# A change to a kernel

A Trainium2 kernel in Tile for eight cores. Each change is traced through the code before it is run; then its result is given, and at the end why.

## The kernel

This version passes the check below. Parts that the changes do not touch are left out, as marked.

~~~python
import math
import concourse.bass as bass
from concourse import mybir
BF = mybir.dt.bfloat16
F32 = mybir.dt.float32
ALU = mybir.AluOpType
ACT = mybir.ActivationFunctionType
AX = mybir.AxisListType
CORES = ("core_a", "core_b", "hbm")
GROUPS = [list(range(8))]
def input_shard_spec():
    return {
        "L0_attn_a_x": (CORES, None, None),
        "L0_ffn_w1_w": (CORES, None),
        "L0_ffn_w2_w": (CORES, None),
        "L0_ffn_h1_w": (CORES, None),
        "L0_ffn_h2_w": (CORES, None),
        "L0_ffn_w3_w": (None, CORES),
        "L0_ffn_w1_s": (CORES,),
        "L0_ffn_w2_s": (CORES,),
        "L0_ffn_h1_s": (CORES,),
        "L0_ffn_h2_s": (CORES,),
    }
class K:
    pass
def bc(ap, shape):
    return ap.to_broadcast(shape)
def kernel(tc, ins, outs):
    nc = tc.nc
    with (
        tc.tile_pool(name="const", bufs=1) as cp,
        tc.tile_pool(name="work", bufs=2) as wp,
        tc.tile_pool(name="ps", bufs=1, space=bass.MemoryType.PSUM) as pp,
    ):
        _body(tc, nc, ins, outs, cp, wp, pp)
def _body(tc, nc, ins, outs, cp, wp, pp):
    V, S, G, T = nc.vector, nc.scalar, nc.gpsimd, nc.tensor
    I = {k.replace("L0_", ""): v[tuple(slice(None) for _ in v.shape)] for k, v in ins.items()}
    BANKS = {"ffn": 3, "A0": 1, "B0": 1, "A1": 1, "B1": 1, "s": 1}
    def ps(tag, name):
        return pp.tile([128, 512], F32, tag=tag, bufs=BANKS[tag], name=name)
    def tps(tag, name):
        return pp.tile([128, 8, 128], BF, tag=tag, bufs=BANKS[tag], name=name)
    S.preload_act_table_set("natural_log_exp_and_others")
    x_bf = cp.tile([128, 4, 256], BF, name="x_bf")
    nc.sync.dma_start(out=x_bf[:], in_=I["attn_a_x"].rearrange("b (c p) d -> p (b c) d", p=128))
    win = cp.tile([128, 2, 1160], BF, name="win")
    nc.scalar.dma_start(out=win[:], in_=I["attn_a_W_in"].rearrange("(k p) n -> p k n", p=128))
    wn = {}
    for nm, cols in (("w1", 256), ("w2", 256), ("h1", 1024), ("h2", 1024)):
        wn[nm] = wp.tile([128, cols], BF, name="n_" + nm, tag="Off") if cols == 1024 else cp.tile([128, cols], BF, name="n_" + nm)
        nc.sync.dma_start(out=wn[nm][:], in_=I["ffn_" + nm + "_w"])
        wn[nm + "s"] = cp.tile([128, 1], BF, name="s_" + nm)
        nc.sync.dma_start(out=wn[nm + "s"][:], in_=I["ffn_" + nm + "_s"].rearrange("(p o) -> p o", o=1))
    wn["w3"] = cp.tile([128, 2, 128], BF, name="n_w3")
    nc.sync.dma_start(out=wn["w3"][:], in_=I["ffn_w3_w"].rearrange("(m p) i -> p m i", p=128))
    wn["w3s"] = cp.tile([128, 2], BF, name="s_w3")
    nc.sync.dma_start(out=wn["w3s"][:], in_=I["ffn_w3_s"].rearrange("(m p) -> p m", p=128))
    alog = cp.tile([128, 8], BF, name="alog")
    nc.scalar.dma_start(out=alog[:], in_=I["attn_a_A_log"].partition_broadcast(128))
    dtb = cp.tile([128, 8], BF, name="dtb")
    nc.scalar.dma_start(out=dtb[:], in_=I["attn_a_dt_bias"].partition_broadcast(128))
    dsk = cp.tile([128, 8], BF, name="dsk")
    nc.sync.dma_start(out=dsk[:], in_=I["attn_a_D_skip"].partition_broadcast(128))
    wout_n = wp.tile([128, 4, 256], BF, name="wout_n", tag="Tb")
    nc.sync.dma_start(out=wout_n[:], in_=I["attn_a_W_out"].rearrange("(k p) n -> p k n", p=128))
    nw = cp.tile([128, 4], BF, name="nw")
    nc.sync.dma_start(out=nw[:], in_=I["attn_a_norm_weight"].rearrange("(k p) -> p k", p=128))
    wqkv = cp.tile([128, 2, 776], BF, name="wqkv")
    for lo, hi, nm in ((0, 256, "Wk"), (256, 264, "Wb"), (264, 520, "Wv"), (520, 776, "Wq")):
        nc.sync.dma_start(out=wqkv[:, :, lo:hi], in_=I["attn_b_" + nm].rearrange("(k p) n -> p k n", p=128))
    lnw = cp.tile([128, 256], BF, name="lnw")
    nc.sync.dma_start(out=lnw[:], in_=I["attn_b_ln_w"].partition_broadcast(128))
    lnb = cp.tile([128, 256], BF, name="lnb")
    nc.sync.dma_start(out=lnb[:], in_=I["attn_b_ln_b"].partition_broadcast(128))
    epsb = cp.tile([128, 1], F32, name="epsb")
    G.memset(epsb[:], 1e-5)
    ident = cp.tile([128, 128], BF, name="ident")
    G.memset(ident[:], 0.0)
    G.affine_select(out=ident[:], in_=ident[:], pattern=[[-1, 128]], compare_op=ALU.not_equal, fill=1.0, base=0, channel_multiplier=1)
    ones32 = cp.tile([128, 128], F32, name="ones32")
    G.memset(ones32[:], 1.0)
    utri = cp.tile([128, 128], F32, name="utri")
    G.affine_select(out=utri[:], in_=ones32[:], pattern=[[1, 128]], compare_op=ALU.is_ge, fill=0.0, base=0, channel_multiplier=-1)
    s3 = cp.tile([96, 32], BF, name="s3")
    G.memset(s3[:], 0.0)
    for m in range(3):
        G.affine_select(out=s3[:], in_=s3[:], pattern=[[-1, 32]], compare_op=ALU.not_equal, fill=1.0, base=-32 * m, channel_multiplier=1)
    sel = cp.tile([96, 32, 128], BF, name="sel")
    G.tensor_copy(out=sel[:, 0:16], in_=bc(s3[:, 0:16].unsqueeze(2), [96, 16, 128]))
    freq = cp.tile([128, 16], F32, name="freq")
    for i in range(16):
        V.memset(freq[:, i:i + 1], float(10000.0 ** (-i / 16.0) / (2 * math.pi)))
    hpi = cp.tile([128, 1], F32, name="hpi")
    V.memset(hpi[:], 1.5707960)
    mhalf = cp.tile([128, 16], F32, name="mhalf")
    V.memset(mhalf[:], -0.5)
    maskneg = cp.tile([128, 128], BF, name="maskneg")
    G.memset(maskneg[:], 0.0)
    G.affine_select(out=maskneg[:], in_=maskneg[:], pattern=[[1, 128]], compare_op=ALU.is_ge, fill=-1e30, base=0, channel_multiplier=-1)
    def rstd_of(var_ap, name, stream, scale=1.0):
        t = wp.tile([128, 1], F32, name="ve_" + name, tag="ve_" + stream)
        V.tensor_scalar(out=t[:], in0=var_ap, scalar1=scale, scalar2=1e-5, op0=ALU.mult, op1=ALU.add)
        r = wp.tile([128, 1], F32, name="rs_" + name, tag="rs_" + stream)
        G.tensor_tensor(out=r[:], in0=t[:], in1=mhalf[:, 0:1], op=ALU.pow)
        return r
    def ln_stats(src, name, stream):
        st = wp.tile([128, 6], F32, name="st_" + name, tag="st_" + stream)
        V.bn_stats(out=st[:], in_=src)
        mv = wp.tile([128, 2], F32, name="mv_" + name, tag="mv_" + stream)
        V.bn_aggr(out=mv[:], in_=st[:])
        return mv, rstd_of(mv[:, 1:2], name, stream)
    def norm_T(src, mean, r, name, stream, tag, pool=None):
        xn = wp.tile([128, 256], BF, name="xn_" + name, tag="xn_" + stream)
        V.tensor_scalar(out=xn[:], in0=src, scalar1=mean, scalar2=r, op0=ALU.subtract, op1=ALU.mult)
        p = tps(tag, "trp_" + name)
        for k in range(2):
            T.transpose(p[:, k, :], xn[:, k * 128:(k + 1) * 128], ident[:])
        if pool is not None:
            xT = pool.tile([128, 2, 128], BF, name="xT_" + name)
        else:
            xT = wp.tile([128, 2, 128], BF, name="xT_" + name, tag="xT_" + stream)
        S.copy(out=xT[:], in_=p[:, 0:2, :])
        return xT
    def ln_T(src, name, stream, tag):
        mv, r = ln_stats(src, name, stream)
        return norm_T(src, mv[:, 0:1], r[:], name, stream, tag)
    mva = cp.tile([128, 4, 2], F32, name="mva")
    for c in range(4):
        st = wp.tile([128, 6], F32, name=f"st_a{c}", tag="st_a")
        V.bn_stats(out=st[:], in_=x_bf[:, c, :])
        V.bn_aggr(out=mva[:, c, :], in_=st[:])
    every = {}
    nblk = {"w1": 2, "w2": 2, "h1": 8, "h2": 8, "w3": 2}
    mine = {n: wp.tile([128, b * 128], BF, name="mine_" + n, tag="NT") if b == 8 else cp.tile([128, b * 128], BF, name="mine_" + n) for n, b in (("w12", 4), ("h1", 8), ("h2", 8), ("w3", 2))}
    for n, b in (("w12", 4), ("h1", 8), ("h2", 8), ("w3", 2)):
        every[n] = cp.tile([128, 8, b * 128], BF, name="ev_" + n)
    sf = {}
    def prep_weights():
        for nm, dst, off, tag in (("w1", "w12", 0, "A1"), ("w2", "w12", 2, "A1"), ("h1", "h1", 0, "B1"), ("h2", "h2", 0, "A1"), ("w3", "w3", 0, "B1")):
            sf[nm] = cp.tile([128, 2 if nm == "w3" else 1], F32, name="sf_" + nm)
            V.tensor_scalar_mul(out=sf[nm][:], in0=wn[nm + "s"][:], scalar1=0.5 if nm == "w2" else 1.0)
            src = wn[nm]
            if nm == "w3":
                for m in range(2):
                    V.tensor_scalar_mul(out=src[:, m, :], in0=src[:, m, :], scalar1=sf[nm][:, m:m + 1])
            else:
                V.tensor_scalar_mul(out=src[:], in0=src[:], scalar1=sf[nm][:])
            p = tps(tag, "wt_" + nm)
            nb = nblk[nm]
            for j in range(nb):
                s_ = src[:, j, :] if nm == "w3" else src[:, j * 128:(j + 1) * 128]
                T.transpose(p[:, j, :], s_, ident[:])
            V.tensor_copy(out=mine[dst][:, off * 128:(off + nb) * 128], in_=p[:, 0:nb, :].rearrange("p a b -> p (a b)"))
        with tc.collective(replica_groups=GROUPS, shared_outs=[every[n][:] for n in ("w12", "h1", "h2", "w3")], sems=4) as cc:
            for i, n in enumerate(("w12", "h1", "h2", "w3")):
                cc.remote_dma_broadcast_einops(every[n][:], mine[n][:], remote_sem=cc.sems[i], repeat="R p f -> S p R f")
            for i, n in enumerate(("w12", "h1", "h2", "w3")):
                cc.wait_inc(cc.sems[i], 16, acquire=[every[n][:]])
    sz = cp.tile([128, 4, 512], BF, name="sz")
    L = cp.tile([128, 4, 2, 4, 128], BF, name="L")
    with tc.manual_schedule(engines={mybir.EngineType.Activation}):
        lnv = cp.tile([128, 4], F32, name="lnv")
        ra = cp.tile([128, 4], F32, name="ra")
        S.activation(out=lnv[:], in_=mva[:, :, 1], func=ACT.Ln, bias=epsb[:])
        S.activation(out=ra[:], in_=lnv[:], func=ACT.Exp, scale=-0.5)
        xT = [norm_T(x_bf[:, c, :], mva[:, c, 0:1], ra[:, c:c + 1], f"a{c}", "a", "ffn", pool=cp) for c in range(4)]
        bcs = cp.tile([128, 4, 128], BF, name="bcs")
        dtu = cp.tile([128, 4, 8], F32, name="dtu")
        bcps = []
        for c in range(4):
            p = ps(("A0", "B0", "s", "A0")[c], f"bcp{c}")
            for k in range(2):
                T.matmul(p[:, 0:136], xT[c][:, k, :], win[:, k, 1024:1160], start=(k == 0), stop=(k == 1))
            V.tensor_tensor(out=dtu[:, c, :], in0=p[:, 128:136], in1=dtb[:], op=ALU.add)
            V.tensor_copy(out=bcs[:, c, :], in_=p[:, 0:128])
        av = cp.tile([128, 8], F32, name="av")
        S.activation(out=av[:], in_=alog[:], func=ACT.Exp)
        dt = cp.tile([128, 4, 8], F32, name="dt")
        sp = cp.tile([128, 32], F32, name="sp")
        dtu_f = dtu[:].rearrange("p c h -> p (c h)")
        dt_f = dt[:].rearrange("p c h -> p (c h)")
        V.scalar_tensor_tensor(out=sp[:], in0=dtu_f, scalar=-1.0, in1=dtu_f, op0=ALU.mult, op1=ALU.min)
        S.activation(out=sp[:], in_=sp[:], func=ACT.Exp)
        S.activation(out=sp[:], in_=sp[:], func=ACT.Ln, bias=1.0)
        V.scalar_tensor_tensor(out=dt_f, in0=dtu_f, scalar=0.0, in1=sp[:], op0=ALU.max, op1=ALU.add)
        adt = cp.tile([128, 4, 8], F32, name="adt")
        V.tensor_tensor(out=adt[:], in0=dt[:], in1=bc(av[:].unsqueeze(1), [128, 4, 8]), op=ALU.mult)
        dpre = cp.tile([128, 4, 8], F32, name="dpre")
        V.memset(dpre[:, 0, :], 0.0)
# ... lines 191 to 193 left out
        cum = ps("s", "cum")
        T.matmul(cum[:, 0:32], utri[:], adt_f, start=True, stop=True)
        T.matmul(cum[:, 64:96], ones32[:], adt_f, start=True, stop=True)
        T.matmul(cum[:, 32:64], utri[:], dt_f, start=True, stop=False)
        T.matmul(cum[:, 32:64], ones32[:], dpre[:].rearrange("p c h -> p (c h)"), start=False, stop=True)
        cums = cp.tile([128, 96], F32, name="cums")
        V.tensor_copy(out=cums[:], in_=cum[:, 0:96])
        tl, th, tt = cums[:, 0:32], cums[:, 32:64], cums[:, 64:96]
        tsp = cp.tile([128, 96], BF, name="tsp")
        tr1 = cp.tile([128, 32], F32, name="tr1")
        V.tensor_copy(out=tsp[:, 0:32], in_=tl)
        V.tensor_tensor(out=tr1[:], in0=tl, in1=tsp[:, 0:32], op=ALU.subtract)
        V.tensor_copy(out=tsp[:, 32:64], in_=tr1[:])
        V.tensor_tensor(out=tsp[:, 64:96], in0=tr1[:], in1=tsp[:, 32:64], op=ALU.subtract)
        tpp = tps("s", "tpp")
        T.transpose(tpp[:96, 0, :], tsp[:], ident[:])
        TT = cp.tile([96, 128], BF, name="TT")
        TN = cp.tile([96, 128], BF, name="TN")
        V.tensor_copy(out=TT[:], in_=tpp[:96, 0, :])
        V.tensor_scalar_mul(out=TN[:], in0=tpp[:96, 0, :], scalar1=-1.0)
        edec = cp.tile([128, 32], F32, name="edec")
        S.activation(out=edec[:], in_=tl, func=ACT.Exp, scale=-1.0)
        wdec_i = cp.tile([128, 32], F32, name="wdec_i")
        G.tensor_tensor(out=wdec_i[:], in0=tl, in1=tt, op=ALU.subtract)
        etot = cp.tile([128, 32], F32, name="etot")
        S.activation(out=etot[:], in_=tt, func=ACT.Exp, scale=-1.0)
        wdec = cp.tile([128, 32], F32, name="wdec")
        S.activation(out=wdec[:], in_=wdec_i[:], func=ACT.Exp)
        ang = wp.tile([128, 32, 16], F32, name="ang", tag="PT")
        V.tensor_tensor(out=ang[:], in0=bc(th.unsqueeze(2), [128, 32, 16]), in1=bc(freq[:].unsqueeze(1), [128, 32, 16]), op=ALU.mult)
        MAGIC = 12582912.0
        rnd = wp.tile([128, 32, 16], F32, name="rnd", tag="PT")
        rnc = wp.tile([128, 32, 16], F32, name="rnc", tag="rnc", bufs=1)
        fs = wp.tile([128, 32, 16], F32, name="fs", tag="A16")
        fc = wp.tile([128, 32, 16], F32, name="fc", tag="A16")
        G.tensor_scalar(out=rnc[:], in0=ang[:], scalar1=0.25, scalar2=MAGIC, op0=ALU.add, op1=ALU.add)
        G.tensor_scalar(out=rnc[:], in0=rnc[:], scalar1=-MAGIC, scalar2=None, op0=ALU.add)
        V.tensor_scalar(out=rnd[:], in0=ang[:], scalar1=MAGIC, scalar2=None, op0=ALU.add)
        V.scalar_tensor_tensor(out=fs[:], in0=rnd[:], scalar=-MAGIC, in1=ang[:], op0=ALU.add, op1=ALU.subtract)
        V.tensor_tensor(out=fc[:], in0=rnc[:], in1=ang[:], op=ALU.subtract)
        etp = cp.tile([128, 4, 4], F32, name="etp")
        etv = etot[:].rearrange("p (c a two) -> p c a two", c=4, two=2)
        G.tensor_copy(out=etp[0:64], in_=etv[0:64, :, :, 0])
        G.tensor_copy(out=etp[64:128], in_=etv[64:128, :, :, 1])
        rv = cp.tile([128, 4, 2, 2, 16], BF, name="rv")
        rw = cp.tile([128, 4, 2, 2, 16], BF, name="rw")
        bcv = bcs[:].rearrange("p c (q n) -> p (c q) n", q=2)[:, :, 0:32].rearrange("p cq (i e) -> p cq i e", e=2)
        rvf = rv[:].rearrange("p c q e i -> p (c q) e i")
        rwf = rw[:].rearrange("p c q e i -> p (c q) e i")
        G.tensor_copy(out=rvf[:, :, 0, :], in_=bcv[:, :, :, 0])
        G.tensor_copy(out=rvf[:, :, 1, :], in_=bcv[:, :, :, 1])
        G.tensor_copy(out=rwf[:, :, 0, :], in_=bcv[:, :, :, 1])
        G.tensor_scalar_mul(out=rwf[:, :, 1, :], in0=bcv[:, :, :, 0], scalar1=-1.0)
        G.tensor_copy(out=sel[:, 16:32], in_=bc(s3[:, 16:32].unsqueeze(2), [96, 16, 128]))
        prep_weights()
        for c in range(4):
            for par in range(2):
                lp = ps("ffn", f"lp{c}{par}")
                for hp in range(4):
                    q = c * 8 + hp * 2 + par
                    T.matmul(lp[:, hp * 128:(hp + 1) * 128], sel[:, q, :], TN[:], start=(hp == 0), stop=False)
                selv = sel[:, c * 8:(c + 1) * 8, :].rearrange("p (a two) t -> p a two t", two=2)[:, :, par, :]
                T.matmul(lp[:], TT[:], selv, start=False, stop=False)
                T.matmul(lp[:], ident[:], bc(maskneg[:].unsqueeze(1), [128, 4, 128]), start=False, stop=True)
                S.activation(out=L[:, c, par].rearrange("p a t -> p (a t)"), in_=lp[:], func=ACT.Exp)
        cosd = cp.tile([128, 32, 16], BF, name="cosd")
        sind = cp.tile([128, 32, 16], BF, name="sind")
        S.preload_act_table_set("silu_and_others")
        S.activation(out=sind[:], in_=fs[:], func=ACT.Sin, scale=-6.283185)
        S.activation(out=cosd[:], in_=fc[:], func=ACT.Sin, scale=-6.283185, bias=hpi[:])
        for c in range(4):
            p = ps("ffn", f"zp{c}")
            for k in range(2):
                T.matmul(p[:], xT[c][:, k, :], win[:, k, 0:512], start=(k == 0), stop=(k == 1))
            S.activation(out=sz[:, c, :], in_=p[:], func=ACT.Silu)
    onesb = cp.tile([128, 128], BF, name="onesb")
    G.memset(onesb[:], 1.0)
    negb = cp.tile([128, 128], BF, name="negb")
    G.memset(negb[:], -1.0)
    nwf = cp.tile([128, 4], F32, name="nwf")
    G.tensor_copy(out=nwf[:], in_=nw[:])
    dskx = cp.tile([128, 8, 64], BF, name="dskx")
    G.tensor_copy(out=dskx[:], in_=bc(dsk[:].unsqueeze(2), [128, 8, 64]))
    wout = cp.tile([128, 4, 256], BF, name="wout")
    for k in range(4):
        V.tensor_scalar_mul(out=wout[:, k, :], in0=wout_n[:, k, :], scalar1=nwf[:, k:k + 1])
    Sst = cp.tile([128, 4, 64], F32, name="Sst")
    Sbd = cp.tile([128, 4, 128], BF, name="Sbd")
    G.memset(Sbd[:], 0.0)
    res = cp.tile([128, 4, 256], F32, name="res")
    def mamba(c):
        A, B = f"A{c % 2}", f"B{c % 2}"
# ... lines 286 to 288 left out
        xdt = wp.tile([128, 8, 64], BF, name=f"xdt{c}", tag="xdt")
        xpv = xp[:].rearrange("p (h n) -> p h n", h=8)
        V.tensor_tensor(out=xdt[:], in0=xpv, in1=bc(dt[:, c, :].unsqueeze(2), [128, 8, 64]), op=ALU.mult)
        xsk = wp.tile([128, 8, 64], BF, name=f"xsk{c}", tag="xsk")
        V.tensor_tensor(out=xsk[:], in0=xpv, in1=dskx[:], op=ALU.mult)
        br = wp.tile([128, 2, 8, 64], BF, name=f"br{c}", tag="br")
        cc_ = bc(cosd[:, c * 8:(c + 1) * 8].unsqueeze(2), [128, 8, 2, 16])
        ss_ = bc(sind[:, c * 8:(c + 1) * 8].unsqueeze(2), [128, 8, 2, 16])
        t1 = wp.tile([128, 2, 8, 2, 16], BF, name=f"t1{c}", tag="t1")
        t2 = wp.tile([128, 2, 8, 2, 16], BF, name=f"t2{c}", tag="t2")
# ... lines 299 to 306 left out
        bT = wp.tile([128, 2, 4, 128], BF, name=f"bT{c}", tag="bT")
        (V.tensor_copy if c == 0 else S.copy)(out=bT[:].rearrange("p q a t -> p (q a) t"), in_=tp[:])
        M = wp.tile([128, 2, 4, 128], BF, name=f"M{c}", tag="M")
        scp = [ps((A, B)[par], f"sc{c}{par}") for par in range(2)]
        for hp in range(4):
# ... lines 312 to 314 left out
        for par in range(2):
            V.tensor_tensor(out=M[:, par].rearrange("p a t -> p (a t)"), in0=scp[par][:], in1=L[:, c, par].rearrange("p a t -> p (a t)"), op=ALU.mult)
        if c > 0:
            cd = wp.tile([128, 8, 64], BF, name=f"cd{c}", tag="cd")
# ... lines 319 to 322 left out
            cdT = wp.tile([128, 4, 128], BF, name=f"cdT{c}", tag="cdT")
# ... lines 324 to 331 left out
        if c < 3:
            xw = wp.tile([128, 8, 64], BF, name=f"xw{c}", tag="xw")
# ... lines 334 to 348 left out
        g = wp.tile([128, 512], BF, name=f"g{c}", tag="g")
        V.tensor_tensor(out=g[:], in0=yp[:], in1=sz[:, c, :], op=ALU.mult)
        g2 = wp.tile([128, 512], BF, name=f"g2{c}", tag="ot")
        ssq = wp.tile([128, 1], F32, name=f"ssq{c}", tag="ssq")
        S.activation(out=g2[:], in_=g[:], func=ACT.Square, accum_out=ssq[:])
# ... lines 354 to 357 left out
        gT = wp.tile([128, 4, 128], BF, name=f"gT{c}", tag="gT")
        S.copy(out=gT[:], in_=tp3[:, 0:4, :])
# ... lines 360 to 362 left out
        V.scalar_tensor_tensor(out=res[:, c, :], in0=op[:, 0:256], scalar=rr[:], in1=x_bf[:, c, :], op0=ALU.mult, op1=ALU.add)
    mP = cp.tile([128, 128], BF, name="mP")
    G.affine_select(out=mP[:], in_=onesb[:], pattern=[[1, 128]], compare_op=ALU.is_ge, fill=0.0, base=0, channel_multiplier=-1)
    blk = cp.tile([128, 128], BF, name="blk")
    G.affine_select(out=blk[:], in_=onesb[:], pattern=[[-16, 8], [0, 16]], compare_op=ALU.is_ge, fill=0.0, base=0, channel_multiplier=1)
    G.affine_select(out=blk[:], in_=blk[:], pattern=[[16, 8], [0, 16]], compare_op=ALU.is_ge, fill=0.0, base=15, channel_multiplier=-1)
    mA16 = cp.tile([128, 128], BF, name="mA16")
    G.affine_select(out=mA16[:], in_=negb[:], pattern=[[-16, 8], [0, 16]], compare_op=ALU.is_ge, fill=0.0, base=0, channel_multiplier=1)
    G.affine_select(out=mA16[:], in_=mA16[:], pattern=[[16, 8], [0, 16]], compare_op=ALU.is_ge, fill=0.0, base=15, channel_multiplier=-1)
    G.affine_select(out=mA16[:], in_=mA16[:], pattern=[[-1, 128]], compare_op=ALU.is_gt, fill=0.0, base=0, channel_multiplier=1)
    mOff = cp.tile([128, 128], BF, name="mOff")
    G.affine_select(out=mOff[:], in_=negb[:], pattern=[[-16, 8], [0, 16]], compare_op=ALU.is_ge, fill=0.0, base=-16, channel_multiplier=1)
    bd32 = cp.tile([128, 128], BF, name="bd32")
    G.affine_select(out=bd32[:], in_=onesb[:], pattern=[[-32, 4], [0, 32]], compare_op=ALU.is_ge, fill=0.0, base=0, channel_multiplier=1)
    G.affine_select(out=bd32[:], in_=bd32[:], pattern=[[32, 4], [0, 32]], compare_op=ALU.is_ge, fill=0.0, base=31, channel_multiplier=-1)
    i16 = cp.tile([128, 16], F32, name="i16")
    V.tensor_reduce(out=i16[:], in_=ident[:].rearrange("p (b j) -> p j b", b=8), axis=AX.X, op=ALU.add)
    i16b = cp.tile([128, 8, 16], BF, name="i16b")
    V.tensor_copy(out=i16b[:], in_=bc(i16[:].unsqueeze(1), [128, 8, 16]))
    dexp = cp.tile([128, 8], F32, name="dexp")
    G.memset(dexp[:], -0.5)
    e12, eh1, eh2, ew3 = (every[n] for n in ("w12", "h1", "h2", "w3"))
    def ffn(c, it, dst):
        nT = ln_T(res[:, c, :], f"f{it}{c}", "f", "ffn")
        h1T = wp.tile([128, 8, 128], BF, name=f"h1T{it}{c}", tag="h1T", bufs=3)
        for mg in range(2):
            pa, pb = ps("ffn", f"fa{it}{c}{mg}"), ps("ffn", f"fb{it}{c}{mg}")
            for w, p in ((0, pa), (1, pb)):
                for m in range(4):
                    for k in range(2):
                        T.matmul(p[:, m * 128:(m + 1) * 128], e12[:, mg * 4 + m, (w * 2 + k) * 128:(w * 2 + k + 1) * 128], nT[:, k, :], start=(k == 0), stop=(k == 1))
            th_ = wp.tile([128, 512], BF, name=f"th{it}{c}{mg}", tag="th")
            S.activation(out=th_[:], in_=pa[:], func=ACT.Tanh, scale=0.5)
            u = wp.tile([128, 512], BF, name=f"u{it}{c}{mg}", tag="u")
            V.scalar_tensor_tensor(out=u[:], in0=th_[:], scalar=1.0, in1=pa[:], op0=ALU.add, op1=ALU.mult)
            V.tensor_tensor(out=h1T[:, mg * 4:mg * 4 + 4, :].rearrange("p m t -> p (m t)"), in0=u[:], in1=pb[:], op=ALU.mult)
        cur = h1T
        for li, ew in enumerate((eh1, eh2)):
            nxt = wp.tile([128, 8, 128], BF, name=f"h{li}{it}{c}", tag=f"hT{li}")
            for mg in range(2):
                p = ps("ffn", f"fc{li}{it}{c}{mg}")
                for m in range(4):
                    for k in range(8):
                        T.matmul(p[:, m * 128:(m + 1) * 128], ew[:, mg * 4 + m, k * 128:(k + 1) * 128], cur[:, k, :], start=(k == 0), stop=(k == 7))
                S.activation(out=nxt[:, mg * 4:mg * 4 + 4, :].rearrange("p m t -> p (m t)"), in_=p[:], func=ACT.Gelu)
            cur = nxt
        p = ps("ffn", f"fd{it}{c}")
        for k in range(8):
            T.matmul(p[:, 0:256], cur[:, k, :], ew3[:, k, :], start=(k == 0), stop=(k == 7))
        V.tensor_add(out=dst, in0=p[:, 0:256], in1=res[:, c, :])
    DS = cp.tile([128, 2, 128], F32, name="DS")
    DSb = cp.tile([128, 2, 128], BF, name="DSb")
    def delta(c):
        A, B = f"A{c % 2}", f"B{c % 2}"
        xT2 = ln_T(res[:, c, :], f"d{c}", "d", A)
        kqp = ps(B, f"kqp{c}")
        for g in range(2):
            for w, col in ((0, 0), (1, 520)):
                for k in range(2):
                    T.matmul(kqp[:, (g * 2 + w) * 128:(g * 2 + w + 1) * 128], wqkv[:, k, col + g * 128:col + (g + 1) * 128], xT2[:, k, :],
                             start=(k == 0), stop=(k == 1))
        kb = ps(A, f"kb{c}")
        for k in range(2):
            T.matmul(kb[:, 0:264], xT2[:, k, :], wqkv[:, k, 0:264], start=(k == 0), stop=(k == 1))
        kq = wp.tile([128, 2, 2, 128], BF, name=f"kq{c}", tag="kq")
        S.copy(out=kq[:].rearrange("p g w t -> p (g w t)"), in_=kqp[:])
        k2 = wp.tile([128, 256], F32, name=f"k2{c}", tag="ot")
        S.activation(out=k2[:], in_=kb[:, 0:256], func=ACT.Square)
        tb = wp.tile([128, 8], F32, name=f"tb{c}", tag="tb")
        S.activation(out=tb[:], in_=kb[:, 256:264], func=ACT.Tanh, scale=0.5)
        kt = wp.tile([128, 256], BF, name=f"kt{c}", tag="kt")
        S.copy(out=kt[:], in_=kb[:, 0:256])
# ... lines 435 to 437 left out
        ksq = wp.tile([128, 8], F32, name=f"ksq{c}", tag="ksq")
        V.tensor_reduce(out=ksq[:], in_=k2[:].rearrange("p (h d) -> p h d", h=8), axis=AX.X, op=ALU.add)
        V.tensor_scalar(out=ksq[:], in0=ksq[:], scalar1=1e-24, scalar2=None, op0=ALU.max)
        bet = wp.tile([128, 8], F32, name=f"bet{c}", tag="bet")
        V.tensor_scalar(out=bet[:], in0=tb[:], scalar1=0.5, scalar2=0.5, op0=ALU.mult, op1=ALU.add)
        gam = wp.tile([128, 8], F32, name=f"gam{c}", tag="gam")
        V.reciprocal(out=gam[:], in_=ksq[:])
        V.tensor_tensor(out=gam[:], in0=gam[:], in1=bet[:], op=ALU.mult)
        rn = wp.tile([128, 8], F32, name=f"rn{c}", tag="rn")
        G.tensor_tensor(out=rn[:], in0=ksq[:], in1=dexp[:], op=ALU.pow)
        bn = wp.tile([128, 8], F32, name=f"bn{c}", tag="bn")
        V.scalar_tensor_tensor(out=bn[:], in0=rn[:], scalar=0.5, in1=bet[:], op0=ALU.mult, op1=ALU.mult)
        PT = wp.tile([128, 8, 128], BF, name=f"PT{c}", tag="PT")
        A16 = wp.tile([128, 8, 128], BF, name=f"A16{c}", tag="A16")
        Off = wp.tile([128, 8, 128], BF, name=f"Off{c}", tag="Off")
        hv = lambda t, r: t[:].rearrange("p (g r) t -> p g r t", g=2)[:, :, r, :]
        for r0 in (0, 2):
# ... lines 455 to 460 left out
            for r in (r0, r0 + 1):
                gs = wp.tile([128, 2, 128], BF, name=f"gs{c}{r}", tag="gs", bufs=4)
# ... lines 463 to 468 left out
        tv = wp.tile([128, 256], BF, name=f"tv{c}", tag="tv")
        S.activation(out=tv[:], in_=vp[:, 0:256], func=ACT.Tanh, scale=0.5)
        vv = wp.tile([128, 256], BF, name=f"vv{c}", tag="vv")
        V.scalar_tensor_tensor(out=vv[:], in0=tv[:], scalar=1.0, in1=vp[:, 0:256], op0=ALU.add, op1=ALU.mult)
        rhs = wp.tile([128, 8, 64], BF, name=f"rhs{c}", tag="rhs")
        G.tensor_tensor(out=rhs[:, :, 0:32], in0=vv[:].rearrange("p (h d) -> p h d", h=8), in1=bc(bn[:].unsqueeze(2), [128, 8, 32]), op=ALU.mult)
        G.tensor_tensor(out=rhs[:, :, 32:64], in0=kt[:].rearrange("p (h d) -> p h d", h=8), in1=bc(gam[:].unsqueeze(2), [128, 8, 32]), op=ALU.mult)
        R = i16b
        for it in range(15):
            p = ps(B, f"jac{c}_{it}")
            for h in range(8):
                T.matmul(p[:, h * 16:(h + 1) * 16], A16[:, h, :], R[:, h, :], start=True, stop=True)
            Rn = wp.tile([128, 8, 16], BF, name=f"R{c}_{it}", tag="R", bufs=4)
            V.tensor_tensor(out=Rn[:].rearrange("p h j -> p (h j)"), in0=p[:, 0:128], in1=i16b[:].rearrange("p h j -> p (h j)"), op=ALU.add)
            R = Rn
        Tb = wp.tile([128, 8, 8, 16], BF, name=f"Tb{c}", tag="Tb")
# ... lines 485 to 489 left out
        NT = wp.tile([128, 8, 128], BF, name=f"NT{c}", tag="NT")
        for hh in range(2):
# ... lines 492 to 498 left out
        R0 = wp.tile([128, 8, 64], BF, name=f"R0{c}", tag="R0")
        S.copy(out=R0[:].rearrange("p h d -> p (h d)"), in_=r0p[:])
        U = [R0[:, 0:4, :], R0[:, 4:8, :]]
        for it in range(7):
            for hh in range(2):
                p = ps((A, B)[hh], f"hor{c}_{it}{hh}")
                for h in range(4):
                    T.matmul(p[:, h * 64:(h + 1) * 64], NT[:, hh * 4 + h, :], U[hh][:, h, :], start=True, stop=True)
                Un = wp.tile([128, 4, 64], BF, name=f"U{c}_{it}{hh}", tag=f"U{hh}", bufs=4)
                V.tensor_tensor(out=Un[:].rearrange("p h d -> p (h d)"), in0=p[:, 0:256], in1=R0[:, hh * 4:hh * 4 + 4, :].rearrange("p h d -> p (h d)"), op=ALU.add)
                U[hh] = Un[:]
        Uh = wp.tile([128, 8, 32], BF, name=f"Uh{c}", tag="Uh")
        if c > 0:
            wt = wp.tile([128, 256], BF, name=f"wt{c}", tag="wt")
# ... lines 513 to 517 left out
            wT = wp.tile([128, 2, 128], BF, name=f"wT{c}", tag="wT")
# ... lines 519 to 544 left out
        t = wp.tile([128, 256], F32, name=f"ot{c}", tag="ot")
        V.tensor_scalar(out=t[:], in0=op[:, 0:256], scalar1=mv[:, 0:1], scalar2=r[:], op0=ALU.subtract, op1=ALU.mult)
        V.tensor_tensor(out=t[:], in0=t[:], in1=lnw[:], op=ALU.mult)
        G.tensor_tensor(out=res[:, c, :], in0=res[:, c, :], in1=lnb[:], op=ALU.add)
        V.tensor_tensor(out=res[:, c, :], in0=res[:, c, :], in1=t[:], op=ALU.add)
    outv = outs[0].rearrange("b (c p) d -> c p b d", p=128)
    def final(c):
        fin = wp.tile([128, 256], BF, name=f"fin{c}", tag="fin")
        ffn(c, 1, fin[:])
        ev = wp.tile([128, 8, 256], BF, name=f"evo{c}", tag="evo")
        with tc.collective(replica_groups=GROUPS, shared_outs=[ev[:]], sems=1) as cc:
            cc.remote_dma_broadcast_einops(ev[:], fin[:], remote_sem=cc.sems[0], repeat="R p f -> S p R f")
            cc.wait_inc(cc.sems[0], 16, acquire=[ev[:]])
        nc.sync.dma_start(out=outv[c], in_=ev[:])
    for c in range(4):
# ... lines 560 to 566 left out
~~~

## The check

Each version is built for the chip and then run in the instruction-level simulator with its race detector on. The run must end, and the outputs must be finite and agree with the reference within bounds. A version can fail by a data race, a semaphore race, a deadlock, NaN or inf, wrong values, a read of memory that it has not written, or a refusal by the build. The simulator fills memory that was never written with NaN and refuses most reads of bytes that still belong to an earlier tile. Tile gives a tile its slot at its first write; tiles of one tag take their slots in the order in which the code first writes them, while other ready work may be reordered; a deadlock over slots is found when the kernel is built.

## Change 1, to the kernel above

~~~diff
--- before.py
+++ after.py
@@ -45,7 +45,9 @@
     x_bf = cp.tile([128, 4, 256], BF, name="x_bf")
     nc.sync.dma_start(out=x_bf[:], in_=I["attn_a_x"].rearrange("b (c p) d -> p (b c) d", p=128))
     win = cp.tile([128, 2, 1160], BF, name="win")
-    nc.scalar.dma_start(out=win[:], in_=I["attn_a_W_in"].rearrange("(k p) n -> p k n", p=128))
+    winv = I["attn_a_W_in"].rearrange("(k p) n -> p k n", p=128)
+    nc.scalar.dma_start(out=win[:, :, 1024:1160], in_=winv[:, :, 1024:1160])
+    nc.scalar.dma_start(out=win[:, :, 0:1024], in_=winv[:, :, 0:1024])
     wn = {}
     for nm, cols in (("w1", 256), ("w2", 256), ("h1", 1024), ("h2", 1024)):
         wn[nm] = wp.tile([128, cols], BF, name="n_" + nm, tag="Off") if cols == 1024 else cp.tile([128, cols], BF, name="n_" + nm)
@@ -86,8 +88,6 @@
     G.memset(s3[:], 0.0)
     for m in range(3):
         G.affine_select(out=s3[:], in_=s3[:], pattern=[[-1, 32]], compare_op=ALU.not_equal, fill=1.0, base=-32 * m, channel_multiplier=1)
-    sel = cp.tile([96, 32, 128], BF, name="sel")
-    G.tensor_copy(out=sel[:, 0:16], in_=bc(s3[:, 0:16].unsqueeze(2), [96, 16, 128]))
     freq = cp.tile([128, 16], F32, name="freq")
     for i in range(16):
         V.memset(freq[:, i:i + 1], float(10000.0 ** (-i / 16.0) / (2 * math.pi)))
@@ -126,56 +126,60 @@
         mv, r = ln_stats(src, name, stream)
         return norm_T(src, mv[:, 0:1], r[:], name, stream, tag)
     mva = cp.tile([128, 4, 2], F32, name="mva")
-    for c in range(4):
-        st = wp.tile([128, 6], F32, name=f"st_a{c}", tag="st_a")
-        V.bn_stats(out=st[:], in_=x_bf[:, c, :])
-        V.bn_aggr(out=mva[:, c, :], in_=st[:])
     every = {}
     nblk = {"w1": 2, "w2": 2, "h1": 8, "h2": 8, "w3": 2}
     mine = {n: wp.tile([128, b * 128], BF, name="mine_" + n, tag="NT") if b == 8 else cp.tile([128, b * 128], BF, name="mine_" + n) for n, b in (("w12", 4), ("h1", 8), ("h2", 8), ("w3", 2))}
     for n, b in (("w12", 4), ("h1", 8), ("h2", 8), ("w3", 2)):
         every[n] = cp.tile([128, 8, b * 128], BF, name="ev_" + n)
     sf = {}
-    def prep_weights():
-        for nm, dst, off, tag in (("w1", "w12", 0, "A1"), ("w2", "w12", 2, "A1"), ("h1", "h1", 0, "B1"), ("h2", "h2", 0, "A1"), ("w3", "w3", 0, "B1")):
-            sf[nm] = cp.tile([128, 2 if nm == "w3" else 1], F32, name="sf_" + nm)
-            V.tensor_scalar_mul(out=sf[nm][:], in0=wn[nm + "s"][:], scalar1=0.5 if nm == "w2" else 1.0)
-            src = wn[nm]
-            if nm == "w3":
-                for m in range(2):
-                    V.tensor_scalar_mul(out=src[:, m, :], in0=src[:, m, :], scalar1=sf[nm][:, m:m + 1])
-            else:
-                V.tensor_scalar_mul(out=src[:], in0=src[:], scalar1=sf[nm][:])
-            p = tps(tag, "wt_" + nm)
-            nb = nblk[nm]
-            for j in range(nb):
-                s_ = src[:, j, :] if nm == "w3" else src[:, j * 128:(j + 1) * 128]
-                T.transpose(p[:, j, :], s_, ident[:])
-            V.tensor_copy(out=mine[dst][:, off * 128:(off + nb) * 128], in_=p[:, 0:nb, :].rearrange("p a b -> p (a b)"))
-        with tc.collective(replica_groups=GROUPS, shared_outs=[every[n][:] for n in ("w12", "h1", "h2", "w3")], sems=4) as cc:
-            for i, n in enumerate(("w12", "h1", "h2", "w3")):
-                cc.remote_dma_broadcast_einops(every[n][:], mine[n][:], remote_sem=cc.sems[i], repeat="R p f -> S p R f")
-            for i, n in enumerate(("w12", "h1", "h2", "w3")):
-                cc.wait_inc(cc.sems[i], 16, acquire=[every[n][:]])
+    WT = {}
+    def scale_w(nm):
+        sf[nm] = cp.tile([128, 2 if nm == "w3" else 1], F32, name="sf_" + nm)
+        G.tensor_scalar_mul(out=sf[nm][:], in0=wn[nm + "s"][:], scalar1=0.5 if nm == "w2" else 1.0)
+        src = wn[nm]
+        if nm == "w3":
+            for m in range(2):
+                G.tensor_scalar_mul(out=src[:, m, :], in0=src[:, m, :], scalar1=sf[nm][:, m:m + 1])
+        else:
+            G.tensor_scalar_mul(out=src[:], in0=src[:], scalar1=sf[nm][:])
+    def tr_w(dst, parts, tag):
+        p = tps(tag, "wt_" + dst)
+        o = 0
+        for nm in parts:
+            for j in range(nblk[nm]):
+                s_ = wn[nm][:, j, :] if nm == "w3" else wn[nm][:, j * 128:(j + 1) * 128]
+                T.transpose(p[:, o, :], s_, ident[:])
+                o += 1
+        WT[dst] = (p, o)
+    def ev_w(dst):
+        p, o = WT[dst]
+        S.copy(out=mine[dst][:], in_=p[:, 0:o, :].rearrange("p a b -> p (a b)"))
     sz = cp.tile([128, 4, 512], BF, name="sz")
     L = cp.tile([128, 4, 2, 4, 128], BF, name="L")
-    with tc.manual_schedule(engines={mybir.EngineType.Activation}):
+    for nm in ("w1", "w2", "h1", "h2", "w3"):
+        scale_w(nm)
+    ET = mybir.EngineType
+    with tc.manual_schedule(engines={ET.Activation, ET.PE, ET.DVE}):
+        for c in range(4):
+            st = wp.tile([128, 6], F32, name=f"st_a{c}", tag="st_a")
+            V.bn_stats(out=st[:], in_=x_bf[:, c, :])
+            V.bn_aggr(out=mva[:, c, :], in_=st[:])
         lnv = cp.tile([128, 4], F32, name="lnv")
         ra = cp.tile([128, 4], F32, name="ra")
         S.activation(out=lnv[:], in_=mva[:, :, 1], func=ACT.Ln, bias=epsb[:])
         S.activation(out=ra[:], in_=lnv[:], func=ACT.Exp, scale=-0.5)
         xT = [norm_T(x_bf[:, c, :], mva[:, c, 0:1], ra[:, c:c + 1], f"a{c}", "a", "ffn", pool=cp) for c in range(4)]
+        av = cp.tile([128, 8], F32, name="av")
+        S.activation(out=av[:], in_=alog[:], func=ACT.Exp)
         bcs = cp.tile([128, 4, 128], BF, name="bcs")
         dtu = cp.tile([128, 4, 8], F32, name="dtu")
-        bcps = []
+        bcp = []
         for c in range(4):
-            p = ps(("A0", "B0", "s", "A0")[c], f"bcp{c}")
+            p = ps(("A0", "B0", "A1", "B1")[c], f"bcp{c}")
+            bcp.append(p)
             for k in range(2):
                 T.matmul(p[:, 0:136], xT[c][:, k, :], win[:, k, 1024:1160], start=(k == 0), stop=(k == 1))
             V.tensor_tensor(out=dtu[:, c, :], in0=p[:, 128:136], in1=dtb[:], op=ALU.add)
-            V.tensor_copy(out=bcs[:, c, :], in_=p[:, 0:128])
-        av = cp.tile([128, 8], F32, name="av")
-        S.activation(out=av[:], in_=alog[:], func=ACT.Exp)
         dt = cp.tile([128, 4, 8], F32, name="dt")
         sp = cp.tile([128, 32], F32, name="sp")
         dtu_f = dtu[:].rearrange("p c h -> p (c h)")
@@ -183,6 +187,12 @@
         V.scalar_tensor_tensor(out=sp[:], in0=dtu_f, scalar=-1.0, in1=dtu_f, op0=ALU.mult, op1=ALU.min)
         S.activation(out=sp[:], in_=sp[:], func=ACT.Exp)
         S.activation(out=sp[:], in_=sp[:], func=ACT.Ln, bias=1.0)
+        tr_w("w12", ("w1", "w2"), "s")
+        zp = [ps("ffn", f"zp{c}") for c in range(4)]
+        def zmm(c):
+            for k in range(2):
+                T.matmul(zp[c][:], xT[c][:, k, :], win[:, k, 0:512], start=(k == 0), stop=(k == 1))
+        zmm(0)
         V.scalar_tensor_tensor(out=dt_f, in0=dtu_f, scalar=0.0, in1=sp[:], op0=ALU.max, op1=ALU.add)
         adt = cp.tile([128, 4, 8], F32, name="adt")
         V.tensor_tensor(out=adt[:], in0=dt[:], in1=bc(av[:].unsqueeze(1), [128, 4, 8]), op=ALU.mult)
@@ -191,81 +201,105 @@
         for c in range(1, 4):
             V.tensor_add(out=dpre[:, c, :], in0=dpre[:, c - 1, :], in1=dt[:, c - 1, :])
         adt_f = adt[:].rearrange("p c h -> p (c h)")
+        ev_w("w12")
+        for c in range(4):
+            S.copy(out=bcs[:, c, :], in_=bcp[c][:, 0:128])
         cum = ps("s", "cum")
+        T.matmul(cum[:, 32:64], utri[:], dt_f, start=True, stop=False)
         T.matmul(cum[:, 0:32], utri[:], adt_f, start=True, stop=True)
         T.matmul(cum[:, 64:96], ones32[:], adt_f, start=True, stop=True)
-        T.matmul(cum[:, 32:64], utri[:], dt_f, start=True, stop=False)
         T.matmul(cum[:, 32:64], ones32[:], dpre[:].rearrange("p c h -> p (c h)"), start=False, stop=True)
         cums = cp.tile([128, 96], F32, name="cums")
         V.tensor_copy(out=cums[:], in_=cum[:, 0:96])
         tl, th, tt = cums[:, 0:32], cums[:, 32:64], cums[:, 64:96]
+        MAGIC = 12582912.0
+        ang = wp.tile([128, 32, 16], F32, name="ang", tag="PT")
+        rnd = wp.tile([128, 32, 16], F32, name="rnd", tag="PT")
+        fs = wp.tile([128, 32, 16], F32, name="fs", tag="A16")
+        fc = wp.tile([128, 32, 16], F32, name="fc", tag="A16")
+        cosd = cp.tile([128, 32, 16], BF, name="cosd")
+        sind = cp.tile([128, 32, 16], BF, name="sind")
+        def rot(lo, hi):
+            n = hi - lo
+            V.tensor_tensor(out=ang[:, lo:hi], in0=bc(th[:, lo:hi].unsqueeze(2), [128, n, 16]), in1=bc(freq[:].unsqueeze(1), [128, n, 16]), op=ALU.mult)
+            V.tensor_scalar(out=rnd[:, lo:hi], in0=ang[:, lo:hi], scalar1=MAGIC, scalar2=None, op0=ALU.add)
+            V.scalar_tensor_tensor(out=fs[:, lo:hi], in0=rnd[:, lo:hi], scalar=-MAGIC, in1=ang[:, lo:hi], op0=ALU.add, op1=ALU.subtract)
+            V.tensor_scalar(out=rnd[:, lo:hi], in0=ang[:, lo:hi], scalar1=0.25, scalar2=MAGIC, op0=ALU.add, op1=ALU.add)
+            V.scalar_tensor_tensor(out=fc[:, lo:hi], in0=rnd[:, lo:hi], scalar=-MAGIC, in1=ang[:, lo:hi], op0=ALU.add, op1=ALU.subtract)
+        def sincos(lo, hi):
+            S.activation(out=sind[:, lo:hi], in_=fs[:, lo:hi], func=ACT.Sin, scale=-6.283185)
+            S.activation(out=cosd[:, lo:hi], in_=fc[:, lo:hi], func=ACT.Sin, scale=-6.283185, bias=hpi[:])
+        edec = cp.tile([128, 32], F32, name="edec")
+        etot = cp.tile([128, 32], F32, name="etot")
+        wdec = cp.tile([128, 32], F32, name="wdec")
+        wdec_i = cp.tile([128, 32], F32, name="wdec_i")
+        S.activation(out=edec[:], in_=tl, func=ACT.Exp, scale=-1.0)
+        S.activation(out=etot[:], in_=tt, func=ACT.Exp, scale=-1.0)
+        V.tensor_tensor(out=wdec_i[:], in0=tl, in1=tt, op=ALU.subtract)
+        S.activation(out=wdec[:], in_=wdec_i[:], func=ACT.Exp)
+        S.preload_act_table_set("silu_and_others")
+        rot(0, 8)
+        sincos(0, 8)
         tsp = cp.tile([128, 96], BF, name="tsp")
         tr1 = cp.tile([128, 32], F32, name="tr1")
         V.tensor_copy(out=tsp[:, 0:32], in_=tl)
         V.tensor_tensor(out=tr1[:], in0=tl, in1=tsp[:, 0:32], op=ALU.subtract)
         V.tensor_copy(out=tsp[:, 32:64], in_=tr1[:])
         V.tensor_tensor(out=tsp[:, 64:96], in0=tr1[:], in1=tsp[:, 32:64], op=ALU.subtract)
+        tr_w("h1", ("h1",), "A0")
         tpp = tps("s", "tpp")
         T.transpose(tpp[:96, 0, :], tsp[:], ident[:])
         TT = cp.tile([96, 128], BF, name="TT")
         TN = cp.tile([96, 128], BF, name="TN")
         V.tensor_copy(out=TT[:], in_=tpp[:96, 0, :])
         V.tensor_scalar_mul(out=TN[:], in0=tpp[:96, 0, :], scalar1=-1.0)
-        edec = cp.tile([128, 32], F32, name="edec")
-        S.activation(out=edec[:], in_=tl, func=ACT.Exp, scale=-1.0)
-        wdec_i = cp.tile([128, 32], F32, name="wdec_i")
-        G.tensor_tensor(out=wdec_i[:], in0=tl, in1=tt, op=ALU.subtract)
-        etot = cp.tile([128, 32], F32, name="etot")
-        S.activation(out=etot[:], in_=tt, func=ACT.Exp, scale=-1.0)
-        wdec = cp.tile([128, 32], F32, name="wdec")
-        S.activation(out=wdec[:], in_=wdec_i[:], func=ACT.Exp)
-        ang = wp.tile([128, 32, 16], F32, name="ang", tag="PT")
-        V.tensor_tensor(out=ang[:], in0=bc(th.unsqueeze(2), [128, 32, 16]), in1=bc(freq[:].unsqueeze(1), [128, 32, 16]), op=ALU.mult)
-        MAGIC = 12582912.0
-        rnd = wp.tile([128, 32, 16], F32, name="rnd", tag="PT")
-        rnc = wp.tile([128, 32, 16], F32, name="rnc", tag="rnc", bufs=1)
-        fs = wp.tile([128, 32, 16], F32, name="fs", tag="A16")
-        fc = wp.tile([128, 32, 16], F32, name="fc", tag="A16")
-        G.tensor_scalar(out=rnc[:], in0=ang[:], scalar1=0.25, scalar2=MAGIC, op0=ALU.add, op1=ALU.add)
-        G.tensor_scalar(out=rnc[:], in0=rnc[:], scalar1=-MAGIC, scalar2=None, op0=ALU.add)
-        V.tensor_scalar(out=rnd[:], in0=ang[:], scalar1=MAGIC, scalar2=None, op0=ALU.add)
-        V.scalar_tensor_tensor(out=fs[:], in0=rnd[:], scalar=-MAGIC, in1=ang[:], op0=ALU.add, op1=ALU.subtract)
-        V.tensor_tensor(out=fc[:], in0=rnc[:], in1=ang[:], op=ALU.subtract)
-        etp = cp.tile([128, 4, 4], F32, name="etp")
-        etv = etot[:].rearrange("p (c a two) -> p c a two", c=4, two=2)
-        G.tensor_copy(out=etp[0:64], in_=etv[0:64, :, :, 0])
-        G.tensor_copy(out=etp[64:128], in_=etv[64:128, :, :, 1])
-        rv = cp.tile([128, 4, 2, 2, 16], BF, name="rv")
-        rw = cp.tile([128, 4, 2, 2, 16], BF, name="rw")
-        bcv = bcs[:].rearrange("p c (q n) -> p (c q) n", q=2)[:, :, 0:32].rearrange("p cq (i e) -> p cq i e", e=2)
-        rvf = rv[:].rearrange("p c q e i -> p (c q) e i")
-        rwf = rw[:].rearrange("p c q e i -> p (c q) e i")
-        G.tensor_copy(out=rvf[:, :, 0, :], in_=bcv[:, :, :, 0])
-        G.tensor_copy(out=rvf[:, :, 1, :], in_=bcv[:, :, :, 1])
-        G.tensor_copy(out=rwf[:, :, 0, :], in_=bcv[:, :, :, 1])
-        G.tensor_scalar_mul(out=rwf[:, :, 1, :], in0=bcv[:, :, :, 0], scalar1=-1.0)
-        G.tensor_copy(out=sel[:, 16:32], in_=bc(s3[:, 16:32].unsqueeze(2), [96, 16, 128]))
-        prep_weights()
+        zmm(1)
+        S.activation(out=sz[:, 0, :], in_=zp[0][:], func=ACT.Silu)
+        ev_w("h1")
+        zmm(2)
+        S.activation(out=sz[:, 1, :], in_=zp[1][:], func=ACT.Silu)
+        tr_w("h2", ("h2",), "A1")
+        zmm(3)
+        S.activation(out=sz[:, 2, :], in_=zp[2][:], func=ACT.Silu)
+        S.activation(out=sz[:, 3, :], in_=zp[3][:], func=ACT.Silu)
+        rot(8, 32)
+        sincos(8, 32)
+        ev_w("h2")
+        S.preload_act_table_set("natural_log_exp_and_others")
+    etp = cp.tile([128, 4, 4], F32, name="etp")
+    etv = etot[:].rearrange("p (c a two) -> p c a two", c=4, two=2)
+    G.tensor_copy(out=etp[0:64], in_=etv[0:64, :, :, 0])
+    G.tensor_copy(out=etp[64:128], in_=etv[64:128, :, :, 1])
+    rv = cp.tile([128, 4, 2, 2, 16], BF, name="rv")
+    rw = cp.tile([128, 4, 2, 2, 16], BF, name="rw")
+    bcv = bcs[:].rearrange("p c (q n) -> p (c q) n", q=2)[:, :, 0:32].rearrange("p cq (i e) -> p cq i e", e=2)
+    rvf = rv[:].rearrange("p c q e i -> p (c q) e i")
+    rwf = rw[:].rearrange("p c q e i -> p (c q) e i")
+    G.tensor_copy(out=rvf[:, :, 0, :], in_=bcv[:, :, :, 0])
+    G.tensor_copy(out=rvf[:, :, 1, :], in_=bcv[:, :, :, 1])
+    G.tensor_copy(out=rwf[:, :, 0, :], in_=bcv[:, :, :, 1])
+    G.tensor_scalar_mul(out=rwf[:, :, 1, :], in0=bcv[:, :, :, 0], scalar1=-1.0)
+    def decay(c):
+        for par in range(2):
+            lp = ps("ffn", f"lp{c}{par}")
+            for hp in range(4):
+                q = c * 8 + hp * 2 + par
+                T.matmul(lp[:, hp * 128:(hp + 1) * 128], bc(s3[:, q:q + 1], [96, 128]), TN[:], start=(hp == 0), stop=False)
+            s3v = s3[:, c * 8:(c + 1) * 8].rearrange("p (a two) -> p a two", two=2)[:, :, par]
+            T.matmul(lp[:], TT[:], bc(s3v.unsqueeze(2), [96, 4, 128]), start=False, stop=False)
+            T.matmul(lp[:], ident[:], bc(maskneg[:].unsqueeze(1), [128, 4, 128]), start=False, stop=True)
+            S.activation(out=L[:, c, par].rearrange("p a t -> p (a t)"), in_=lp[:], func=ACT.Exp)
+    with tc.manual_schedule(engines={ET.Activation}):
         for c in range(4):
-            for par in range(2):
-                lp = ps("ffn", f"lp{c}{par}")
-                for hp in range(4):
-                    q = c * 8 + hp * 2 + par
-                    T.matmul(lp[:, hp * 128:(hp + 1) * 128], sel[:, q, :], TN[:], start=(hp == 0), stop=False)
-                selv = sel[:, c * 8:(c + 1) * 8, :].rearrange("p (a two) t -> p a two t", two=2)[:, :, par, :]
-                T.matmul(lp[:], TT[:], selv, start=False, stop=False)
-                T.matmul(lp[:], ident[:], bc(maskneg[:].unsqueeze(1), [128, 4, 128]), start=False, stop=True)
-                S.activation(out=L[:, c, par].rearrange("p a t -> p (a t)"), in_=lp[:], func=ACT.Exp)
-        cosd = cp.tile([128, 32, 16], BF, name="cosd")
-        sind = cp.tile([128, 32, 16], BF, name="sind")
-        S.preload_act_table_set("silu_and_others")
-        S.activation(out=sind[:], in_=fs[:], func=ACT.Sin, scale=-6.283185)
-        S.activation(out=cosd[:], in_=fc[:], func=ACT.Sin, scale=-6.283185, bias=hpi[:])
-        for c in range(4):
-            p = ps("ffn", f"zp{c}")
-            for k in range(2):
-                T.matmul(p[:], xT[c][:, k, :], win[:, k, 0:512], start=(k == 0), stop=(k == 1))
-            S.activation(out=sz[:, c, :], in_=p[:], func=ACT.Silu)
+            decay(c)
+        S.preload_act_table_set("gelu_and_others")
+    tr_w("w3", ("w3",), "B1")
+    ev_w("w3")
+    with tc.collective(replica_groups=GROUPS, shared_outs=[every[n][:] for n in ("w12", "h1", "h2", "w3")], sems=4) as cc:
+        for i, n in enumerate(("w12", "h1", "h2", "w3")):
+            cc.remote_dma_broadcast_einops(every[n][:], mine[n][:], remote_sem=cc.sems[i], repeat="R p f -> S p R f")
+        for i, n in enumerate(("w12", "h1", "h2", "w3")):
+            cc.wait_inc(cc.sems[i], 16, acquire=[every[n][:]])
     onesb = cp.tile([128, 128], BF, name="onesb")
     G.memset(onesb[:], 1.0)
     negb = cp.tile([128, 128], BF, name="negb")
@@ -382,8 +416,11 @@
     dexp = cp.tile([128, 8], F32, name="dexp")
     G.memset(dexp[:], -0.5)
     e12, eh1, eh2, ew3 = (every[n] for n in ("w12", "h1", "h2", "w3"))
+    def hi():
+        return tc.high_priority()
     def ffn(c, it, dst):
-        nT = ln_T(res[:, c, :], f"f{it}{c}", "f", "ffn")
+        with hi():
+            nT = ln_T(res[:, c, :], f"f{it}{c}", "f", "ffn")
         h1T = wp.tile([128, 8, 128], BF, name=f"h1T{it}{c}", tag="h1T", bufs=3)
         for mg in range(2):
             pa, pb = ps("ffn", f"fa{it}{c}{mg}"), ps("ffn", f"fb{it}{c}{mg}")
@@ -392,10 +429,11 @@
                     for k in range(2):
                         T.matmul(p[:, m * 128:(m + 1) * 128], e12[:, mg * 4 + m, (w * 2 + k) * 128:(w * 2 + k + 1) * 128], nT[:, k, :], start=(k == 0), stop=(k == 1))
             th_ = wp.tile([128, 512], BF, name=f"th{it}{c}{mg}", tag="th")
-            S.activation(out=th_[:], in_=pa[:], func=ACT.Tanh, scale=0.5)
             u = wp.tile([128, 512], BF, name=f"u{it}{c}{mg}", tag="u")
-            V.scalar_tensor_tensor(out=u[:], in0=th_[:], scalar=1.0, in1=pa[:], op0=ALU.add, op1=ALU.mult)
-            V.tensor_tensor(out=h1T[:, mg * 4:mg * 4 + 4, :].rearrange("p m t -> p (m t)"), in0=u[:], in1=pb[:], op=ALU.mult)
+            with hi():
+                S.activation(out=th_[:], in_=pa[:], func=ACT.Tanh, scale=0.5)
+                V.scalar_tensor_tensor(out=u[:], in0=th_[:], scalar=1.0, in1=pa[:], op0=ALU.add, op1=ALU.mult)
+                V.tensor_tensor(out=h1T[:, mg * 4:mg * 4 + 4, :].rearrange("p m t -> p (m t)"), in0=u[:], in1=pb[:], op=ALU.mult)
         cur = h1T
         for li, ew in enumerate((eh1, eh2)):
             nxt = wp.tile([128, 8, 128], BF, name=f"h{li}{it}{c}", tag=f"hT{li}")
@@ -404,12 +442,14 @@
                 for m in range(4):
                     for k in range(8):
                         T.matmul(p[:, m * 128:(m + 1) * 128], ew[:, mg * 4 + m, k * 128:(k + 1) * 128], cur[:, k, :], start=(k == 0), stop=(k == 7))
-                S.activation(out=nxt[:, mg * 4:mg * 4 + 4, :].rearrange("p m t -> p (m t)"), in_=p[:], func=ACT.Gelu)
+                with hi():
+                    S.activation(out=nxt[:, mg * 4:mg * 4 + 4, :].rearrange("p m t -> p (m t)"), in_=p[:], func=ACT.Gelu)
             cur = nxt
         p = ps("ffn", f"fd{it}{c}")
         for k in range(8):
             T.matmul(p[:, 0:256], cur[:, k, :], ew3[:, k, :], start=(k == 0), stop=(k == 7))
-        V.tensor_add(out=dst, in0=p[:, 0:256], in1=res[:, c, :])
+        with hi():
+            V.tensor_add(out=dst, in0=p[:, 0:256], in1=res[:, c, :])
     DS = cp.tile([128, 2, 128], F32, name="DS")
     DSb = cp.tile([128, 2, 128], BF, name="DSb")
     def delta(c):
@@ -426,7 +466,7 @@
             T.matmul(kb[:, 0:264], xT2[:, k, :], wqkv[:, k, 0:264], start=(k == 0), stop=(k == 1))
         kq = wp.tile([128, 2, 2, 128], BF, name=f"kq{c}", tag="kq")
         S.copy(out=kq[:].rearrange("p g w t -> p (g w t)"), in_=kqp[:])
-        k2 = wp.tile([128, 256], F32, name=f"k2{c}", tag="ot")
+        k2 = wp.tile([128, 256], F32, name=f"k2{c}", tag="k2")
         S.activation(out=k2[:], in_=kb[:, 0:256], func=ACT.Square)
         tb = wp.tile([128, 8], F32, name=f"tb{c}", tag="tb")
         S.activation(out=tb[:], in_=kb[:, 256:264], func=ACT.Tanh, scale=0.5)
@@ -478,7 +518,7 @@
             p = ps(B, f"jac{c}_{it}")
             for h in range(8):
                 T.matmul(p[:, h * 16:(h + 1) * 16], A16[:, h, :], R[:, h, :], start=True, stop=True)
-            Rn = wp.tile([128, 8, 16], BF, name=f"R{c}_{it}", tag="R", bufs=4)
+            Rn = wp.tile([128, 8, 16], BF, name=f"R{c}_{it}", tag=f"R{c % 2}", bufs=3)
             V.tensor_tensor(out=Rn[:].rearrange("p h j -> p (h j)"), in0=p[:, 0:128], in1=i16b[:].rearrange("p h j -> p (h j)"), op=ALU.add)
             R = Rn
         Tb = wp.tile([128, 8, 8, 16], BF, name=f"Tb{c}", tag="Tb")
@@ -504,7 +544,7 @@
                 p = ps((A, B)[hh], f"hor{c}_{it}{hh}")
                 for h in range(4):
                     T.matmul(p[:, h * 64:(h + 1) * 64], NT[:, hh * 4 + h, :], U[hh][:, h, :], start=True, stop=True)
-                Un = wp.tile([128, 4, 64], BF, name=f"U{c}_{it}{hh}", tag=f"U{hh}", bufs=4)
+                Un = wp.tile([128, 4, 64], BF, name=f"U{c}_{it}{hh}", tag=f"U{hh}{c % 2}", bufs=3)
                 V.tensor_tensor(out=Un[:].rearrange("p h d -> p (h d)"), in0=p[:, 0:256], in1=R0[:, hh * 4:hh * 4 + 4, :].rearrange("p h d -> p (h d)"), op=ALU.add)
                 U[hh] = Un[:]
         Uh = wp.tile([128, 8, 32], BF, name=f"Uh{c}", tag="Uh")
~~~

### Trace

1. The diff in order.
   - `win` load: split into columns 1024:1160 and 0:1024, both on the ACT queue.
   - `sel` removed (8 KiB per partition).
   - The `mva` loop moves into a manual region.
   - `prep_weights` becomes `scale_w` (G), `tr_w` (PE, tags s, A0, A1, B1) and `ev_w` (ACT).
   - The manual region now fixes ACT, PE and DVE. `bcp` uses A0, B0, A1, B1. `bcs` is evacuated on ACT. `zp` tiles (tag ffn, 3 banks) move earlier.
   - The four `cum` matmuls (tag s, one bank) are reordered.
   - `rot`/`sincos` replace the `rnc` path. `wdec_i` moves to DVE.
   - `decay` reads `s3` by broadcast, in a second manual region. The collective comes after it.
   - `ffn` gains `hi()` contexts. Tags `k2`, `R{c % 2}` and `U{hh}{c % 2}` are new.

2. `win` load. The halves 1024:1160 and 0:1024 tile 0:1160 exactly, and both use `winv` of the same rearranged source. The `bcp` matmuls read 1024:1160. `zmm` reads 0:512. The remaining columns are also covered, so any reader in 512:1024 finds written bytes. Closed.

3. Weights. `scale_w` on GpSimd touches only SBUF: `wn[nm]`, `wn[nm + "s"]` and `sf[nm]`. `tr_w("w12", ("w1","w2"), "s")` writes blocks 0..3 of p, and `ev_w` copies `p[:, 0:4, :]` into `mine["w12"]`, 512 columns. For h1 and h2, o = 8 and 1024 columns fit a `[128, 8, 128]` bf16 bank of 2048 bytes. For w3, o = 2 and 256 columns. Block order (w1 at 0, w2 at 2) equals the old offsets. GpSimd touches no PSUM here.

4. Can the fixed orders deadlock on tag ffn? First writes: trp_a0..a3, then zp0..zp3, with 3 banks. trp_a3 needs trp_a0 freed by the ACT copy of `norm_T`, and the second xn slot is recycled by the transposes. zp0 needs trp_a1 freed, zp1 trp_a2, zp2 trp_a3: all early ACT copies. zp3 needs zp0 freed by `S.activation(out=sz[:, 0, :]...`. On ACT that stands after `sincos(0, 8)` and before `ev_w("h1")`, and it waits only on zmm(0), which PE issued long before. No cycle.

5. Tag s: wt_w12, cum, tpp, one bank. PE issues tr_w w12, zmm(0), then cum. cum waits for `ev_w("w12")`, which on ACT precedes the `bcs` copies and `edec`, the first ACT instruction needing cums. tpp waits for `V.tensor_copy(out=cums[:], ...)` and for tsp, both on DVE ahead of TT. Tag A0: wt_h1 waits for the bcp0 readers, dtu on DVE and `bcs` on ACT, both earlier. A1: wt_h2 waits for the bcp2 readers likewise. B1: wt_w3 follows bcp3. Every wait points back in its own queue's order.

6. `cum`, matmul by matmul. PE is in `manual_schedule`, so the written order is issued:
   (a) `T.matmul(cum[:, 32:64], utri[:], dt_f, start=True, stop=False)`
   (b) `cum[:, 0:32]`, adt_f, start=True
   (c) `cum[:, 64:96]`, adt_f, start=True
   (d) `cum[:, 32:64]`, ones32, dpre, start=False.
   All four write 128 partitions of one bank. Question: does (d) still add onto (a)?

7. The Trainium skill's PSUM page states that a matmul with `first_mm` clears the written bits of the whole 2 KiB bank over the quadrants it writes, not only of its own columns, and that a later matmul without that flag overwrites where the bit is clear. Run by hand: after (a), bits 32..63 are set. (b) clears the whole bank, then sets 0..31. (c) clears again, then sets 64..95. At (d), bits 32..63 are clear, so `ones32 @ dpre` replaces the partial sum from (a). The old order put (a) third and (d) directly after it, with no start in between, so the sum held. Columns 0:32 and 64:96 keep their data, since only bits are cleared and nothing writes those columns again.

8. Effect. `th = cums[:, 32:64]` should be the running sum of dt inside chunk c plus the sum of earlier chunks. It is now only the earlier-chunk sum. For c = 0, `V.memset(dpre[:, 0, :], 0.0)` makes th = 0 for all 128 tokens. For c = 1..3 th is the same at every token of a chunk. `rot` forms ang = th · freq, with freq[0] = 1/(2π), so the rotation loses its dependence on position inside a chunk. dt is a softplus, positive, and its sum over up to 128 tokens would normally be a sizeable angle. The result is finite: sin and cos of bounded arguments.

9. Does anything make it harmless? `cosd`/`sind` feed `cc_` and `ss_` in mamba; the lines combining them are partly left out, but those names rotate B and C there, and mamba's output reaches `res` through `op`. Relative rotation between two tokens of one chunk becomes zero where it should be the dt sum between them, so scores change. No later write repairs cols 32:64.

10. `rot` otherwise: rnd is rewritten for fc only after fs read it, on DVE with Tile's dependency. fc = round(ang + 0.25) − ang, as the old rnc route. Slices 0:8 and 8:32 cover 32, and mamba reads whole c·8 ranges. Values are right given th.

11. `decay`: lhsT `bc(s3[:, q:q + 1], [96, 128])` is `[96, 128]` with a zero step. The old sel row held the same repeated values. The moving operand `[96, 4, 128]` is 512 columns. Only hp = 0 has start, and the other columns then find clear bits and overwrite; the two full-bank matmuls accumulate. Correct.

12. Space: sel (8 KiB) and rnc (2 KiB) go. k2 adds 2 × 1 KiB, R goes from 4 × 256 to 6 × 256 B, U from 8 × 512 to 12 × 512 B. Net less. The collective reads mine tiles written by `ev_w`, all four before it. The three slots of R and U exceed the two alive in each chain.

13. Forecast: no cycle, unwritten read or illegal operand appears on the printed lines. The one fault met is certain on every schedule: on the chip, by the PSUM page, (d) overwrites rather than accumulates, silently, leaving finite but wrong rotation angles. Wrong values are expected at the comparison; the only reservation is how strongly the bounds feel the angles.

Verdict before the run: it gives wrong values (chance of passing: 5 in 100).

### Result

The version was refused by the build.

~~~text
AssertionError: In a pool, same tags must have the same bufs, align_bytes and offset, but bufs 2 != 3 or align_bytes 32 != 32 or offset None != None for R0
~~~

## Why change 1 failed

Another version passed the same check. Against the failing version:

~~~diff
--- before.py
+++ after.py
@@ -205,9 +205,9 @@
         for c in range(4):
             S.copy(out=bcs[:, c, :], in_=bcp[c][:, 0:128])
         cum = ps("s", "cum")
-        T.matmul(cum[:, 32:64], utri[:], dt_f, start=True, stop=False)
         T.matmul(cum[:, 0:32], utri[:], adt_f, start=True, stop=True)
         T.matmul(cum[:, 64:96], ones32[:], adt_f, start=True, stop=True)
+        T.matmul(cum[:, 32:64], utri[:], dt_f, start=True, stop=False)
         T.matmul(cum[:, 32:64], ones32[:], dpre[:].rearrange("p c h -> p (c h)"), start=False, stop=True)
         cums = cp.tile([128, 96], F32, name="cums")
         V.tensor_copy(out=cums[:], in_=cum[:, 0:96])
@@ -518,7 +518,7 @@
             p = ps(B, f"jac{c}_{it}")
             for h in range(8):
                 T.matmul(p[:, h * 16:(h + 1) * 16], A16[:, h, :], R[:, h, :], start=True, stop=True)
-            Rn = wp.tile([128, 8, 16], BF, name=f"R{c}_{it}", tag=f"R{c % 2}", bufs=3)
+            Rn = wp.tile([128, 8, 16], BF, name=f"R{c}_{it}", tag=f"jR{c % 2}", bufs=3)
             V.tensor_tensor(out=Rn[:].rearrange("p h j -> p (h j)"), in0=p[:, 0:128], in1=i16b[:].rearrange("p h j -> p (h j)"), op=ALU.add)
             R = Rn
         Tb = wp.tile([128, 8, 8, 16], BF, name=f"Tb{c}", tag="Tb")
~~~

The change renames the Jacobi tile's tag to `tag=f"R{c % 2}", bufs=3`. For even `c` that string is `R0`. The same function `delta` already holds `R0 = wp.tile([128, 8, 64], BF, name=f"R0{c}", tag="R0")` in the same pool `wp`, created with `bufs=2`. Two tiles of one tag with different buffer counts meet the builder's check, and the message gives the rule: in a pool, the same tag must have the same `bufs`, `align_bytes` and `offset`. Its values fit exactly: `bufs 2 != 3 ... for R0`; alignment and offset agree (32 and 32, None and None). In `delta(0)` the Jacobi tile comes before the `R0` tile, so the clash is likely met at that pair, though the message names only the tag.

In the first kernel the Jacobi tag was plain `"R"`, a different string from `"R0"`, which kept them apart. The repair's `tag=f"jR{c % 2}"` gives `jR0` and `jR1`, which no other printed tile uses; that cures the collision.

The repair's other hunk restores the `cum` matmul order. It does not bear on the message, but it removes a second fault that the refusal hid: a `start=True` between the two matmuls on columns 32:64 clears the bank's written bits. No run shows that fault's outcome (not run).

On a chip. The build refuses this version, so no program exists and nothing reaches a chip.

The trace in hindsight. Step 12 was the place: "R goes from 4 × 256 to 6 × 256 B" counts bytes for the new tag and never evaluates `f"R{c % 2}"` to `R0` and `R1`, nor compares them with the tags already in `wp`. It was assumed that a new tag string is a fresh tag. Step 1 had already stated this: it lists `R{c % 2}` among the tags that "are new", which is false for even `c`, where the tag is the existing `R0`. The printed line `tag="R0"` a little further down in `delta`, with the pool's `bufs=2`, showed the clash. Step 13 therefore went wrong in saying that the only fault met was `cum`.

Steps 6 and 7 stand by the PSUM page's zero-region rule: with the changed order, the start flags on columns 0:32 and 64:96 clear the bits of 32:64 before the accumulating matmul. The passing version does not have that fault, because it puts the two matmuls on 32:64 next to each other. It lay behind a build refusal, so ranking it first was wrong.

To carry over. When a change builds a tag from a format string, expand it for every value and compare each result with all tags of the same pool; a tag that already exists must have the same `bufs`, or the build refuses it.
